# A change to a kernel

A Trainium2 kernel in raw Bass. Each change is traced through the code before it is run; then its result is given, and at the end why.

## The inputs

From the reference program:

~~~python
kernel_name = 'mk_xattn_seq_d4_seqx_r4_45b73f'
~~~

The reference program's inputs, by name, type and shape:

~~~text
x: float32 [8, 512, 256]
ctx_1024: float32 [8, 512, 256]
mask_BxSxS2_bk0: bool [8, 512, 512]
mask_SxS_bk1: bool [512, 512]
L0_xattn_qn_w: float32 [256]
L0_xattn_qn_b: float32 [256]
L0_xattn_cn_w: float32 [256]
L0_xattn_cn_b: float32 [256]
L0_xattn_n2_w: float32 [256]
L0_xattn_n2_b: float32 [256]
L0_xattn_q_w: float32 [256, 256]
L0_xattn_kv_w: float32 [256, 512]
L0_xattn_proj_w: float32 [256, 256]
L0_xattn_proj_b: float32 [256]
L0_xattn_fc1_w: float32 [256, 1024]
L0_xattn_fc1_b: float32 [1024]
L0_xattn_fc2_w: float32 [1024, 256]
L0_xattn_fc2_b: float32 [256]
L1_xattn_ca_qw: float32 [256, 256]
L1_xattn_ca_qb: float32 [256]
L1_xattn_ca_kw: float32 [256, 256]
L1_xattn_ca_kb: float32 [256]
L1_xattn_ca_vw: float32 [256, 256]
L1_xattn_ca_vb: float32 [256]
L1_xattn_ca_ow: float32 [256, 256]
L1_xattn_ca_ob: float32 [256]
L1_xattn_sa_qw: float32 [256, 256]
L1_xattn_sa_qb: float32 [256]
L1_xattn_sa_kw: float32 [256, 256]
L1_xattn_sa_kb: float32 [256]
L1_xattn_sa_vw: float32 [256, 256]
L1_xattn_sa_vb: float32 [256]
L1_xattn_sa_ow: float32 [256, 256]
L1_xattn_sa_ob: float32 [256]
L1_xattn_w1: float32 [256, 1024]
L1_xattn_b1: float32 [1024]
L1_xattn_w2: float32 [1024, 256]
L1_xattn_b2: float32 [256]
L1_xattn_ln1_g: float32 [256]
L1_xattn_ln1_b: float32 [256]
L1_xattn_ln2_g: float32 [256]
L1_xattn_ln2_b: float32 [256]
L1_xattn_ln3_g: float32 [256]
L1_xattn_ln3_b: float32 [256]
L2_xattn_ln1_g: float32 [256]
L2_xattn_ln1_b: float32 [256]
L2_xattn_w_qkv: float32 [768, 256]
L2_xattn_w_prj1: float32 [256, 256]
L2_xattn_b_prj1: float32 [256]
L2_xattn_ln2_g: float32 [256]
L2_xattn_ln2_b: float32 [256]
L2_xattn_w_q: float32 [256, 256]
L2_xattn_w_kv: float32 [512, 256]
L2_xattn_w_prj2: float32 [256, 256]
L2_xattn_b_prj2: float32 [256]
L2_xattn_ln3_g: float32 [256]
L2_xattn_ln3_b: float32 [256]
L2_xattn_w_fc1: float32 [1024, 256]
L2_xattn_b_fc1: float32 [1024]
L2_xattn_w_fc2: float32 [256, 1024]
L2_xattn_b_fc2: float32 [256]
L3_xattn_wq: float32 [256, 1024]
L3_xattn_wk: float32 [256, 1024]
L3_xattn_wv: float32 [256, 1024]
L3_xattn_wo: float32 [1024, 256]
L3_xattn_norm_w: float32 [256]
~~~

## The kernel

This version passes the check below. Parts that the changes do not touch are left out, as marked.

~~~python
from contextlib import ExitStack
import numpy as np
import concourse.bass as bass
from concourse import mybir
P = 128
B = 8
S = 512
D = 256
C = D // P
T = S // P
H = 16
DH = D // H
DL = 64
HL = H * DL
# ... lines 15 to 19 left out
NP = H // 2
PAIRS = B * NP
QC = S // DL
# ... lines 23 to 34 left out
CAUSAL = 3
# ... lines 36 to 42 left out
def uses_at(text):
    return [(int(names[0]), use) for names in (part.split() for part in text.split(",")) for use in names[1:]]
def columns_of(use):
    return slice(HALF * int(use[2]), HALF * (int(use[2]) + 1)) if use[2:] else slice(0, S)
# ... lines 47 to 52 left out
NXT_USES = {True: uses_at("6 x0, 7 x1, 9 q0, 16 k0, 21 q1, 23 k1, 24 m0, 27 v0, 29 v1"),
            False: uses_at("6 x0, 7 x1, 9 q00, 10 q01, 11 k00, 13 k01, 21 q10, 23 q11, 25 k10, 26 m0, 27 k11, 29 v0, 31 v1")}
# ... lines 55 to 60 left out
        last = [(0, 1, 1)] + 3 * [(1, 1, 0)] if out > IN_BLOCK else 4 * [(0, 0, 0)]
# ... lines 62 to 72 left out
class Body:
    def __init__(self, prev, cur, nxt, count_masks=False):
# ... lines 75 to 91 left out
        self.order = {(who, u): i for i, (_, who, u) in enumerate(self.uses)}
    def maxima(self):
        n, steps = LEADS[self.mlp] if self.cur is not None else 2 * STEPS, []
        for i, counts in enumerate(maxima_plan(self.mlp, self.out)):
            if self.cur is None and i < STEPS // 2:
                steps.append(([], [], []))
                continue
            step = []
            for k in counts:
                pairs = range(n, n + k)
                n += k
                step.append([divmod(at, 2 * STEPS) for at in pairs if at < 2 * STEPS or self.nxt is not None])
            steps.append(tuple(step))
# ... lines 105 to 109 left out
def tail_extras(n, kt):
    b, m = divmod(n, NP)
    names = []
    if kt == 0 and n + 2 < PAIRS:
        names.append(f"q{n + 2}")
    if kt == 1 and n + 2 < PAIRS:
# ... lines 116 to 132 stand in the diff
class Place:
    def __init__(self, body, before, step=0, i=0):
        self.body, self.before, self.step, self.i = body, before, step, i
    def fills(self, who, use):
        return self.i * self.step + (self.before + self.body.order[who, use])
    def start(self):
        return self.i * self.step + self.before
    def named(self, who, begins):
        return [use for _, owner, use in self.body.uses if owner == who and use.startswith(begins)]
# ... lines 142 to 145 left out
def schedule():
    out = [(0, [(Body(None, None, 0), None, None, 0)])]
    for s in range(5):
        out.append((0, [(Body(s - 1 if s else None, s, s), B - 1, 0, 1)]))
        out.append((B // 2 - 1, [(Body(s, s, s), o - 1, o, o + 1) for o in (1, 2)]))
        out.append((0, [(Body(s, s, s + 1 if s < 4 else None, count_masks=s == 1), B - 2, B - 1, 0)]))
    out.append((0, [(Body(4, None, None), B - 1, None, None)]))
    return out
def with_leads(parts):
    bodies = [body for _, part in parts for body, *_ in part]
    for body, after in zip(bodies, bodies[1:]):
        body.out = LEADS[after.mlp]
    return parts
SCHEDULE = with_leads(schedule())
FILLS = sum(len(body.uses) * max(turns, 1) for turns, bodies in SCHEDULE for body, *_ in bodies)
# ... lines 161 to 165 left out
for _s in BIASED:
    VECS[f"kb{_s}"] = C
    for _n in ("q", "k"):
        VECS[f"{_n}0_{_s}"] = VECS[f"{_n}1_{_s}"] = C
VECS["k0"] = VECS["k1"] = VECS["mine0"] = VECS["mine1"] = 1
# ... lines 171 to 201 left out
def build(nc, x, ctx, ctxT, maskB, maskBT, maskS, maskST, vecs, wa, wm1, wm2, w5, eye, tri, triT, out):
    with ExitStack() as stack:
        def sb(name, shape, dt=F32):
            return stack.enter_context(nc.sbuf_tensor(name, shape, dt))
        def ps(name, shape):
            return stack.enter_context(nc.psum_tensor(name, shape, F32))
        def semaphore(name):
            return stack.enter_context(nc.semaphore(name))
        sem = {n: semaphore(n) for n in PER[0]}
        small_full = semaphore("small_full")
        small_read = semaphore("small_read")
        tail_small_full = [semaphore(f"tail_small_full{i}") for i in range(2)]
        tail_small_read = [semaphore(f"tail_small_read{i}") for i in range(2)]
        consts_in = semaphore("consts_in")
        consts_set = semaphore("consts_set")
        qkv_in = semaphore("qkv_in")
        wo_in = semaphore("wo_in")
        wm_in = semaphore("wm_in")
        w5_in = semaphore("w5_in")
        maskS_in = semaphore("maskS_in")
        pensS = semaphore("pensS")
        valid_set = semaphore("valid_set")
        valid_out = semaphore("valid_out")
        valid_in = semaphore("valid_in")
        tail_set = semaphore("tail_set")
        tail_x_in = [semaphore(f"tail_x_in{i}") for i in range(2)]
        tail_c_in = [semaphore(f"tail_c_in{i}") for i in range(2)]
        tail_stats = semaphore("tail_stats")
        tail_moments = semaphore("tail_moments")
        tail_variance = semaphore("tail_variance")
        tail_rstd = semaphore("tail_rstd")
        tail_normed = semaphore("tail_normed")
        tail_s_full = semaphore("tail_s_full")
        tail_s_read = semaphore("tail_s_read")
# ... lines 236 to 242 stand in the diff
            return u.b * PER[u.s][name] + (AHEAD.get(name, 0) + B * sum(PER[i][name] for i in range(u.s)) + k)
        def wait_taken(eng, place, who, use):
            eng.wait_ge(small_read, place.fills(who, use) + 2)
        def walk(eng, run):
            before = 0
            for turns, bodies in SCHEDULE:
                step = sum(len(body.uses) for body, *_ in bodies)
                def one_turn(i, before):
                    for body, *bs in bodies:
                        units = [None if st is None else Unit(st, 2 * i + o if turns else o, o % 2)
                                 for st, o in zip((body.prev, body.cur, body.nxt), bs)]
                        run(Place(body, before, step if turns else 0, i), *units)
                        before += len(body.uses)
                if turns:
                    with eng.Fori(0, turns) as i:
                        one_turn(i, before)
                else:
                    one_turn(0, before)
                before += step * max(turns, 1)
                yield before
            assert before == FILLS
        def tail_bank(name):
            return TAIL_AT[name] % 2
        def tail_fills(name):
            return TAIL_AT[name] // 2
        x_mid = nc.dram_tensor("x_mid", (B, S, D), F32).ap()
        o_mid = nc.dram_tensor("o_mid", (2, G, P, S), F32).ap()
        r_mid = nc.dram_tensor("r_mid", (2, G, 4, S), F32).ap()
        valid_mid = nc.dram_tensor("valid_mid", (1, S), F32).ap()
        xw = sb("xw", [P, T, D])
        xe = sb("xe", [P, T, D])
        xn = sb("xn", [P, T, D])
        hT = sb("hT", [P, C, S])
        cT = sb("cT", [P, C, S])
        gel = sb("gel", [P, FC, S])
        gel_flat = gel[:].rearrange("p m n -> p (m n)")
        stats = sb("stats", [P, 2, T, 6])
        mom = sb("mom", [P, 2, T, 2])
        var = sb("var", [P, 4, T])
        rstd = sb("rstd", [P, 2, T])
# ... lines 283 to 290 stand in the diff
        oN = sb("oN", [P, 4, S])
        sums = sb("sums", [P, DL])
        rsum = sb("rsum", [P, 2, DL])
        nmb4 = sb("nmb4", [P, G, T, P], BF16)
        pens = sb("pens_sb", [P, 3, T * S], BF16)
        log_limit = sb("log_limit", [P, 1])
        valid = sb("valid", [P, S])
        valid64 = sb("valid64", [P, DL])
        vtmp = sb("vtmp", [P, S])
        Wqkv = sb("Wqkv", [P, N_QKV])
        Wo = sb("Wo", [P, N_WO])
        W1 = sb("W1", [P, C, FF])
        W2 = sb("W2", [P, FC, D])
        vec = sb("vec", [P, NVEC])
        v_row = Wqkv[:, 3 * C * D:]
        o_row, z_row = Wo[:, C * D:(C + 1) * D], Wo[:, (C + 1) * D:]
# ... lines 307 to 318 stand in the diff
        oT = out5[:, 1, 0:2 * S].rearrange("p (a n) -> p a n", a=2)
        pensM = [pens[:, 0, :], pens[:, 1, :]]
        pensE = [pens[:, 2, :], out5[:, 1, 6 * S:8 * S].bitcast(BF16)]
        lims = [parts[:, i * T * S:(i + 1) * T * S] for i in range(2)]
        masks = out5[:, 1, 2 * S:4 * S].bitcast(U8).rearrange("p (a n) -> p a n", a=2)
        cw = gel_flat[:, 0:T * D].rearrange("p (t d) -> p t d", t=T)
        cn = gel_flat[:, T * D:2 * T * D].rearrange("p (t d) -> p t d", t=T)
        hM = out5[:, 1, 4 * S:6 * S].rearrange("p (c n) -> p c n", c=C)
        oC, rB = oN[:, 0:C, :], oN[:, C:2 * C, :]
# ... lines 328 to 350 stand in the diff
            return tiles[u.parity if u.s == 0 else 0]
        def rows_of(j):
            return slice(32 * j, 32 * (j + 1))
        psS_both = ps("psS", [P, 2, S])
        psT_all = ps("psT", [P, 4, S])
        psS = [psS_both[:, i, :] for i in range(2)]
        psT = [psT_all[:, i, :] for i in range(4)]
        psO = ps("psO", [P, S])
        small = ps("small", [P, S])
        psO5 = [psO[:], psT[2]]
        tail_small = [small[:], psT[3]]
        block = stack.enter_context(nc.Block())
        @block.sync
        def _(sp):
# ... lines 365 to 372 left out
            def gather_outputs(u):
# ... lines 374 to 376 left out
                sp.dma_start(sums[:], strips[:, :, DH, :].rearrange("g j (q n) -> g j q n", n=DL)).then_inc(sem["sums_in"], 16)
                for c in range(C):
                    for a in range(2):
                        g = 2 * c + a
                        sp.dma_start(oC[DL * a:DL * (a + 1), c, :], strips[g, :, 0:DH, :]).then_inc(sem["o_in"], 16)
            def spread_recips(u):
                sp.wait_ge(sem["recip"], count("recip", u, PER[u.s]["recip"]))
                sp.dma_start(r_mid[u.parity].rearrange("g j (q n) -> (g j q) n", n=DL), rsum[:, 0, :]).then_inc(sem["recip_out"], 16)
                sp.wait_ge(sem["recip_out"], count("recip_out", u, 16))
                for c in range(C):
                    rows = r_mid[u.parity, 2 * c:2 * c + 2].rearrange("a j n -> (a j) n")
                    rows = bass.AP(tensor=rows.tensor, offset=rows.offset, ap=[list(rows.ap[0]), [0, DH], list(rows.ap[1])])
                    sp.dma_start(rB[:, c, :], rows).then_inc(sem["recip_in"], 16)
            def store(place, u):
                dst = tokens(at_row(x_mid, u))
                wait_taken(sp, place, "prev", "z" if u.s in MLP else place.last("prev", "y"))
                sp.dma_start(dst, xe[:]).then_inc(sem["x_out"], 16)
# ... lines 394 to 435 left out
            for dst, src in ((vec[:], vecs), (ident[:], eye), (trif[:, 0], tri), (trif[:, 1], triT)):
                sp.dma_start(dst, src).then_inc(consts_in, 16)
# ... lines 438 to 441 left out
            for n, _ in enumerate(walk(sp, body)):
                s, kind = divmod(n - 1, 3)
                if n >= 1 and s < 5 and kind == 0:
                    if s:
                        sp.wait_ge(sem["x_out"], AHEAD["x_out"] + 16 * B * s)
# ... lines 447 to 454 left out
                if n == 6:
# ... lines 456 to 459 left out
                    sp.dma_start(valid64[:], copies.rearrange("h (q n) -> h q n", n=DL)).then_inc(valid_in, 16)
            sp.wait_ge(sem["x_out"], AHEAD["x_out"] + 16 * B * 5)
            for b in range(B):
# ... lines 463 to 465 left out
                if b >= 2:
                    name = f"k{NP * (b - 1) - 1}"
                    sp.wait_ge(tail_small_full[tail_bank(name)], tail_fills(name) + 1)
                sp.dma_start(c5[b % 2], ctxT[b].rearrange("(c p) n -> p c n", p=P)).then_inc(tail_c_in[b % 2], 16)
                if b == 0:
                    for i, dst in enumerate((Wq5[:], Wk5, Wv5, Wo5)):
                        sp.dma_start(dst, w5[i].rearrange("p (c n) -> p c n", c=NP if i == 3 else C)).then_inc(w5_in, 16)
                if b >= 1:
                    name = f"y{b - 1}_{T - 1}"
                    sp.wait_ge(tail_small_read[tail_bank(name)], tail_fills(name) + 2)
                    sp.dma_start(tokens(out[b - 1]), x5[(b - 1) % 2][:]).then_inc(out_stored, 16)
            name = f"y{B - 1}_{T - 1}"
            sp.wait_ge(tail_small_read[tail_bank(name)], tail_fills(name) + 2)
            sp.dma_start(tokens(out[B - 1]), x5[(B - 1) % 2][:]).then_inc(out_stored, 16)
            sp.wait_ge(out_stored, 16 * B)
        @block.tensor
        def _(pe):
# ... lines 483 to 496 left out
            def max_scores(place, u, i, k, ahead):
                g, qt = divmod(i, T)
# ... lines 499 to 513 left out
            def exp_scores(place, u, i):
                g, kt = divmod(i, T)
                c, a, q = g // 2, g % 2, u.parity
                q0 = kt * P if u.s == CAUSAL else 0
# ... lines 518 to 536 left out
            def outputs(place, u, i):
                g, kt = divmod(i, T)
                q0 = kt * P if u.s == CAUSAL else 0
# ... lines 540 to 550 left out
            def fill(place, who, use, prev, cur, nxt):
                u = {"prev": prev, "cur": cur, "nxt": nxt}[who]
                dst = small
# ... lines 554 to 560 left out
                if kind == "k" and use == place.first(who, "k0") and u.s not in OWN_KEYS and u.s:
# ... lines 562 to 564 left out
                if kind == "q" and use == place.first(who, "q0"):
# ... lines 566 to 570 left out
                if kind in "xch":
                    last = transposes(dst, int(use[1]), cn if kind == "c" else xn)
                elif kind in "qkv":
                    keys = hT if u.s in OWN_KEYS else cT
                    i = int(use[1])
                    if kind == "v":
                        last = token_major(dst, tiles_of(use), keys, C, wv)
                    else:
                        last = projection(dst, wq if kind == "q" else wk, slice(i * P, (i + 1) * P), hT if kind == "q" else keys,
                                          columns_of(use))
                elif kind == "m":
                    for qt in range(T):
                        last = nc.tensor.matmul(dst[:, qt * P:(qt + 1) * P], nmb4[:, int(use[1]), qt, :], identb[:],
                                                start=True, stop=True)
                elif kind == "y":
                    last = token_major(dst, tiles_of(use), oC, C, wo)
                else:
                    for kt in range(T):
                        last = nc.tensor.matmul(dst[:], onesb[:], pensE[0][:, kt * S:(kt + 1) * S], start=kt == 0, stop=kt == T - 1)
                last.then_inc(small_full, 1)
            def hidden(place, u, m):
                if m >= 2:
                    pe.wait_ge(sem["f_read"], count("f_read", u, m - 1))
                for c in range(C):
                    if m == 0:
                        pe.wait_ge(small_read, place.fills("prev", f"h{c}") + 2)
                    last = nc.tensor.matmul(psT[m % 2], W1[:, c, m * P:(m + 1) * P], hM[:, c, :], start=c == 0, stop=c == C - 1)
                last.then_inc(sem["f_full"], 1)
            def from_hidden(place, u, t, part):
                if t == 0 and part == 0:
                    pe.wait_ge(sem["f_read"], count("f_read", u, FC))
                dst = psT[2] if t < 2 else small[:]
                for m in range(FC // 2 * part, FC // 2 * (part + 1)):
                    last = nc.tensor.matmul(dst[:, (t % 2) * D:(t % 2 + 1) * D], gel[:, m, t * P:(t + 1) * P], W2[:, m, :],
                                            start=m == 0, stop=m == FC - 1)
                if t == 1 and part:
                    last.then_inc(sem["z_full"], 1)
                if t == 3 and part:
                    last.then_inc(small_full, 1)
            def mlp(place, u, cur, nxt):
# ... lines 611 to 620 left out
                for t in range(T):
                    for part in range(2):
                        from_hidden(place, u, t, part)
                        maximum_next(FC + 2 * t + part)
            def body(place, prev, cur, nxt):
# ... lines 626 to 629 left out
                for i, (before, beside, after) in enumerate(place.body.maxima()):
                    late = place.body.at(2 * i + 1)
                    long = any(use in ("q0", "q1", "k0", "k1", "w") for _, use in late)
                    after_mlp = place.body.mlp and i == MLP_AFTER + 1
                    maxima(before)
# ... lines 635 to 658 left out
            for n, _ in enumerate(walk(pe, body)):
                s, kind = divmod(n - 1, 3)
# ... lines 661 to 664 left out
            def tail_fill(name):
                bank = tail_bank(name)
                dst = tail_small[bank]
                kind = name[0]
                i, part = (int(k) for k in (name[1:] + "_0").split("_")[:2])
                if kind == "x":
                    pe.wait_ge(tail_normed, i + 1)
                if kind == "q" and i % NP == 0:
                    for c in range(C):
                        done = f"x{i // NP}_{c}"
# ... lines 675 to 682 stand in the diff
                    pe.wait_ge(tail_o_scaled, NP * (i + 1))
                pe.wait_ge(tail_small_read[bank], tail_fills(name) + 1)
                if kind == "x":
                    last = transposes(dst, part, xn)
                elif kind in "qk":
                    b, m = divmod(i, NP)
                    last = projection(dst, Wq5 if kind == "q" else Wk5, slice(m * P, (m + 1) * P), hT if kind == "q" else c5[b % 2])
                elif kind == "v":
                    t, half = divmod(part, 2)
# ... lines 692 to 700 stand in the diff
                else:
                    last = token_major(dst, (part,), o5[i % 2], NP, Wo5)
                last.then_inc(tail_small_full[bank], 1)
            def tail_max_scores(at):
                n, qt = divmod(at, T)
                if qt == 0:
                    for name in (f"q{n}", f"k{n}"):
                        pe.wait_ge(tail_small_read[tail_bank(name)], tail_fills(name) + 2)
# ... lines 709 to 716 stand in the diff
                if kt == 0:
                    name = f"m{n}"
                    pe.wait_ge(tail_small_read[tail_bank(name)], tail_fills(name) + 2)
# ... lines 720 to 752 stand in the diff
                tail_exp_scores(at)
                if at + T + 1 < T * PAIRS:
                    tail_max_scores(at + T + 1)
# ... lines 756 to 764 stand in the diff
            for name in TAIL_END:
                tail_fill(name)
        @block.scalar
        def _(act):
            def exponentials(u, i, nth):
                pair = 1 - nth if u.s in MASKED else nth
                q0 = (i % T) * P if u.s == CAUSAL else 0
# ... lines 772 to 774 left out
                two = slice(2 * pair, 2 * pair + 2)
                nc.scalar.activation(probs[:, i % 2, two, q0:S], psT_all[:, two, q0:S], ACT.Exp, scale=float(DH) ** -0.5)\
                    .then_inc(sem["exp_done"], 1)
            def take_outputs(u, g):
# ... lines 779 to 781 left out
                nc.scalar.activation(oT[:, g % 2, :], psO[:], ACT.Copy).then_inc(sem["o_out"], 1)
            def take(place, who, use, prev, cur, nxt):
# ... lines 784 to 794 left out
                elif kind in "qk":
                    for a in range(2):
                        if u.s in BIASED:
                            bias = v_(f"{kind}{a}_{u.s}", c)
                        else:
                            bias = 0.0 if kind == "q" else v_(f"k{a}")
                        last = nc.scalar.activation((Qf if kind == "q" else Kf)[:, u.parity, a, c, tokens], src[:, tokens], ACT.Identity,
# ... lines 802 to 806 left out
            def maximum_penalties(u):
                return nc.scalar.activation(masking(pensM, u), masks[:, 0, :], ACT.Copy, scale=-BIG)
            def score_penalties(u):
                return nc.scalar.activation(masking(pensE, u), masks[:, 1, :], ACT.Copy, scale=-BIG)
            def limits(u):
                return nc.scalar.activation(masking(lims, u), masks[:, 1, :], ACT.Exp, bias=log_limit[:, 0:1], scale=-2.0 * LOG_LIMIT)
            def gelus(u):
                for m in range(FC):
                    act.wait_ge(sem["f_full"], count("f_full", u, m + 1))
                    nc.scalar.activation(gel[:, m, :], psT[m % 2], ACT.Gelu, bias=v_(f"f{u.s}", m)).then_inc(sem["f_read"], 1)
            def body(place, prev, cur, nxt):
                for slot in range(SLOTS):
                    i, half = divmod(slot, 2)
                    if half == 0 and cur is not None:
# ... lines 821 to 826 left out
                    if half == 0 and i % T == 0 and i and cur is not None:
# ... lines 828 to 838 left out
            nc.scalar.activation(identb[:], ident[:], ACT.Copy)
            nc.scalar.activation(tri_row[:, S - P:S], trif[:, 0], ACT.Copy)
            nc.scalar.activation(trib[:], trif[:], ACT.Copy).then_inc(consts_set, 1)
            for n, _ in enumerate(walk(act, body)):
                if n == 4:
                    act.wait_ge(maskS_in, 32)
                    maximum_penalties(Unit(2, 0, 0))
                    score_penalties(Unit(2, 0, 0))
                    limits(Unit(2, 0, 0)).then_inc(pensS, 1)
# ... lines 848 to 854 stand in the diff
                act.wait_ge(tail_small_full[bank], tail_fills(name) + 1)
# ... lines 856 to 884 stand in the diff
                for t in tiles:
                    last = nc.vector.bn_stats(stats[:, k, t, :], src[:, t, :])
                return last
            def aggregate(k):
# ... lines 889 to 891 left out
            def halves(part):
                return range(2 * part, 2 * part + 2)
            def before_attention(u, src, n, part):
                last = token_moments(0, src, halves(part))
                if part == 0:
# ... lines 897 to 901 left out
            def normalise(k, src, dst, tiles=range(T), centre=True):
                for t in tiles:
                    r = rstd[:, k, t:t + 1]
                    if centre:
                        last = nc.vector.tensor_scalar(dst[:, t, :], src[:, t, :], mom[:, k, t, 0:1], r, ALU.subtract, ALU.mult)
                    else:
                        last = nc.vector.tensor_scalar(dst[:, t, :], src[:, t, :], r, None, ALU.mult)
                return last
            def maximum(u, i, k):
                g, qt = divmod(i, T)
                n = (qt + 1) * P if u.s == CAUSAL else S
                row = MAX_ROW[g % 2] + DL * (1 - k)
                dve.wait_ge(sem["s_full"], count("s_full", u, 2 * i + k + 1))
                if reads(u.s) == 2:
                    penalty = tri_row[:, S - n:S] if u.s == CAUSAL else masking(pensM, u)[:, qt * S:(qt + 1) * S]
# ... lines 917 to 921 left out
                    for e in range(2):
                        at = row + 32 * e
                        nc.vector.tensor_tensor_reduce(junk[:, e, 0:n], psS[e][:, 0:n], penalty, 1.0, -3.0e38,
                                                       ALU.add, ALU.max, nmb4[:, g, qt, at:at + 1]).then_inc(sem["s_read"], 1)
                else:
                    nc.vector.tensor_reduce(nmb4[:, g, qt, row:row + 33:32], psS_both[:, :, 0:n], AX, ALU.max)\
# ... lines 928 to 935 left out
            def take(place, who, use, prev, cur, nxt):
# ... lines 937 to 942 left out
                if kind == "v":
                    for i, t in enumerate(tiles_of(use)):
                        dst = V[:, u.parity, t, :, 0:DH]
                        values = src[:, i * D:(i + 1) * D].rearrange("p (h d) -> p h d", h=H)
                        if u.s in BIASED:
                            last = nc.vector.tensor_tensor(dst, values, v_row.rearrange("p (h d) -> p h d", h=H), ALU.add)
                        else:
                            last = nc.vector.tensor_copy(dst, values)
                elif kind == "h":
                    c = int(use[1])
                    last = nc.vector.tensor_scalar(hM[:, c, :], src[:], v_(f"gm{u.s}", c), v_(f"bm{u.s}", c), ALU.mult, ALU.add)
                elif kind == "m":
                    g = int(use[1])
                    with_max = Qf[:, u.parity, g % 2, g // 2, :]
                    last = nc.vector.tensor_tensor(with_max, with_max, src[:], ALU.subtract)
                elif kind == "y":
# ... lines 959 to 963 left out
                    last = nc.vector.tensor_tensor(xs, xs, values, ALU.add)
                else:
                    last = nc.vector.tensor_scalar(valid[:], src[:], 1.0 / BIG, float(S), ALU.mult, ALU.add)
                last.then_inc(small_read, 1)
                if kind == "w":
                    dve.wait_ge(small_read, place.fills(who, use) + 2)
                    nc.vector.tensor_scalar(vtmp[:], valid[:], 1.0, None, ALU.min).then_inc(valid_set, 1)
                    dve.wait_ge(valid_set, 1)
                    nc.vector.reciprocal(valid[:], vtmp[:]).then_inc(valid_set, 1)
                    dve.wait_ge(valid_set, 2)
                    nc.vector.tensor_tensor(valid[:], valid[:], vtmp[:], ALU.mult).then_inc(valid_set, 1)
            def reciprocals(u):
                dve.wait_ge(sem["sums_in"], count("sums_in", u, 16))
                if u.s != 2:
                    nc.vector.reciprocal(rsum[:, 0, :], sums[:]).then_inc(sem["recip"], 1)
                    return
                nc.vector.reciprocal(rsum[:, 1, :], sums[:]).then_inc(sem["recip"], 1)
                dve.wait_ge(sem["recip"], count("recip", u, 1))
                nc.vector.tensor_tensor(rsum[:, 0, :], rsum[:, 1, :], valid64[:], ALU.mult).then_inc(sem["recip"], 1)
            def take_hidden(place, u, k):
                src = (psT[2], small[:])[k]
# ... lines 985 to 990 left out
                nc.vector.tensor_tensor(xs, xs, src.rearrange("p (t n) -> p t n", t=2), ALU.add)\
# ... lines 992 to 1039 left out
            def body(place, prev, cur, nxt):
# ... lines 1041 to 1044 left out
                for i, (before, beside, after) in enumerate(place.body.maxima()):
# ... lines 1046 to 1048 left out
                    maxima(before)
# ... lines 1050 to 1052 left out
                    maxima(beside)
                    between(place, 2 * i + 1, prev, nxt)
                    for who, use in place.body.at(2 * i + 1):
                        take(place, who, use, prev, cur, nxt)
                    maxima(after)
# ... lines 1058 to 1064 stand in the diff
            nc.vector.memset(nmb4[:], 0.0).then_inc(consts_set, 1)
            nc.vector.memset(scratch[:, 2:3], 0.0).then_inc(sem["x_out"], AHEAD["x_out"])
            nc.vector.memset(scratch[:, 0:1], 0.0).then_inc(small_read, 1)
            for i in range(2):
                nc.vector.memset(scratch[:, i + 4:i + 5], 0.0).then_inc(tail_small_read[i], 1)
            dve.wait_ge(consts_in, 16 * 4)
            dve.wait_ge(consts_set, 3)
            for n, _ in enumerate(walk(dve, body)):
                if n == 5:
                    dve.wait_ge(pensS, 1)
                if n == 7:
                    dve.wait_ge(valid_in, 16)
# ... lines 1077 to 1100 stand in the diff
                nc.vector.tensor_reduce(nmb[n % 2][:, qt, 0:P:DL], psS_both[:], AX, ALU.max, negate=True).then_inc(tail_s_read, 1)
            def tail_moments_of(b):
                dve.wait_ge(tail_x_in[b % 2], 16 * (b // 2 + 1))
                token_moments(0, x5[b % 2], range(T)).then_inc(tail_stats, 1)
                dve.wait_ge(tail_stats, b + 1)
                nc.vector.memset(scratch[:, 3:4], 0.0)
                aggregate(0).then_inc(tail_moments, 1)
            def tail_normalise(b):
                dve.wait_ge(tail_rstd, b + 1)
# ... lines 1110 to 1119 stand in the diff
                tail_take(name)
            for at in range(T + 1):
                tail_maximum(at)
# ... lines 1123 to 1136 stand in the diff
        def _(pool):
            def rsqrt(u, n):
                pool.wait_ge(sem["moments"], count("moments", u, n))
                nc.gpsimd.tensor_tensor(var[:, 0, :], mom[:, 0, :, 1], eps[:, 0, :], ALU.add).then_inc(sem["variance"], 1)
                pool.wait_ge(sem["variance"], count("variance", u, n))
                nc.gpsimd.tensor_tensor(rstd[:, 0, :], var[:, 0, :], mhalf[:], ALU.pow).then_inc(sem["rstd"], 1)
            def rsqrt_mlp(u):
                pool.wait_ge(sem["moments_m"], count("moments_m", u, 1))
                nc.gpsimd.tensor_tensor(var[:, 3, :], mom[:, 1, :, 1], eps[:, 0, :], ALU.add).then_inc(sem["variance_m"], 1)
                pool.wait_ge(sem["variance_m"], count("variance_m", u, 1))
                nc.gpsimd.tensor_tensor(rstd[:, 1, :], var[:, 3, :], mhalf[:], ALU.pow).then_inc(sem["rstd_m"], 1)
            def bias_x(r):
                for t in range(T):
                    last = nc.gpsimd.tensor_tensor(xe[:, t, :], xe[:, t, :], r, ALU.add)
                return last
            def q_low(place, u, c):
                wait_taken(pool, place, "nxt", place.last("nxt", f"q{c}"))
                nc.gpsimd.tensor_tensor(var[:, 1 + c, :], mhalf[:], mhalf[:], ALU.mult)
                nc.gpsimd.tensor_copy(Qb[:, u.parity, :, c, :], Qf[:, u.parity, :, c, :]).then_inc(sem["q_low"], 1)
            def scale(u):
                pool.wait_ge(sem["o_in"], count("o_in", u, 64))
                pool.wait_ge(sem["recip_in"], count("recip_in", u, 32))
                nc.gpsimd.tensor_tensor(oC, oC, rB, ALU.mult).then_inc(sem["o_scaled"], 1)
# ... lines 1160 to 1178 left out
            def tail_rsqrt(b):
                pool.wait_ge(tail_moments, b + 1)
                nc.gpsimd.tensor_tensor(var[:, 1, :], mom[:, 0, :, 0], mom[:, 0, :, 0], ALU.mult).then_inc(tail_variance, 1)
                pool.wait_ge(tail_variance, 3 * b + 1)
                nc.gpsimd.tensor_tensor(var[:, 2, :], mom[:, 0, :, 1], var[:, 1, :], ALU.add).then_inc(tail_variance, 1)
                pool.wait_ge(tail_variance, 3 * b + 2)
# ... lines 1185 to 1199 stand in the diff
            pool.wait_ge(consts_set, 3)
            pool.wait_ge(consts_in, 16 * 4)
# ... lines 1202 to 1213 stand in the diff
def columns(v):
    return v.reshape(-1, P).T
def grouped(w):
    return w.reshape(C, 4, 2, DH, -1).transpose(0, 2, 1, 3, 4).reshape(D, -1)
def one_parity(v, a, at_max):
    rows = np.zeros((D // 32, 32), v.dtype)
    rows[:, DH * a:DH * (a + 1)] = v.reshape(-1, 32)[:, DH * a:DH * (a + 1)]
    rows[:, MAX_ROW[a]] = at_max
    return rows.reshape(D)
def kernel(**inputs):
# ... lines 1224 to 1253 left out
    for e in range(2):
        for i, n in ((1, "ca"), (2, "sa")):
            vectors[f"q{e}_{i}"] = one_parity(L1[f"{n}_qb"], e, 0.0)
            vectors[f"k{e}_{i}"] = one_parity(L1[f"{n}_kb"], e, 1.0)
# ... lines 1258 to 1261 left out
    arrays = {
# ... lines 1263 to 1266 left out
        "wm1": np.stack([in_chunks(w).reshape(P, C, FF) for w, _ in mlps]),
        "wm2": np.stack([in_chunks(w).reshape(P, FC, D) for _, w in mlps]),
# ... lines 1269 to 1274 left out
    out = nc.dram_tensor("out", (B, S, D), F32, kind="ExternalOutput").ap()
# ... lines 1276 to 1278 left out
~~~

## The check

Each version is built for the chip and then run in the instruction-level simulator with its race detector on. The run must end, and the outputs must be finite and agree with the reference within bounds. A version can fail by a data race, a semaphore race, a deadlock, NaN or inf, wrong values, a read of memory that it has not written, or a refusal by the build. The simulator fills memory that was never written with NaN and refuses most reads of bytes that still belong to an earlier tile.

## Change 1, to the kernel above

~~~diff
--- before.py
+++ after.py
@@ -116,17 +116,17 @@
         names.append(f"k{n + 2}")
     if kt == 1 and m == 5 and b + 1 < B:
         names += [f"x{b + 1}_{c}" for c in range(C)]
-    if kt == 2 and n:
-        names.append(f"s{n - 1}")
     if kt == 3 and n + 1 < PAIRS:
         names.append(f"m{n + 1}")
-    if kt >= 2 and m in (1, 2) and b:
-        names.append(f"y{b - 1}_{2 * m + kt - 4}")
-    if kt >= 2 and 3 <= m < 7 and b + 1 < B:
-        names.append(f"v{b + 1}_{2 * m + kt - 8}")
+    if kt == 3 and 1 <= m <= T and b:
+        names.append(f"y{b - 1}_{m - 1}")
+    if kt == 2 and m < T:
+        names.append(f"v{b}_{2 * m + 1}")
+    if kt == 2 and m >= T and b + 1 < B:
+        names.append(f"v{b + 1}_{2 * (m - T)}")
     return names
-TAIL_FIRST = [f"x0_{c}" for c in range(C)] + ["q0", "k0", "q1", "k1"] + [f"v0_{i}" for i in range(2 * T)] + ["m0"]
-TAIL_END = [f"s{PAIRS - 1}"] + [f"y{B - 1}_{t}" for t in range(T)]
+TAIL_FIRST = [f"x0_{c}" for c in range(C)] + ["q0", "k0", "q1", "k1"] + [f"v0_{2 * t}" for t in range(T)] + ["m0"]
+TAIL_END = [f"y{B - 1}_{t}" for t in range(T)]
 TAIL = TAIL_FIRST + [name for at in range(PAIRS * T) for name in tail_extras(*divmod(at, T))] + TAIL_END
 TAIL_AT = {name: i for i, name in enumerate(TAIL)}
 assert len(TAIL_AT) == len(TAIL)
@@ -236,7 +236,9 @@
         tail_st_full = semaphore("tail_st_full")
         tail_exp_done = semaphore("tail_exp_done")
         tail_pv_done = semaphore("tail_pv_done")
-        tail_summed = semaphore("tail_summed")
+        tail_o_out = semaphore("tail_o_out")
+        tail_sums_out = semaphore("tail_sums_out")
+        tail_recip = semaphore("tail_recip")
         tail_o_scaled = semaphore("tail_o_scaled")
         out_stored = semaphore("out_stored")
         def count(name, u, k):
@@ -283,8 +285,8 @@
         eps = sb("eps", [P, 2, T])
         mhalf = sb("mhalf", [P, T])
         scratch = sb("scratch", [P, 16])
-        parts = sb("parts", [P, 8 * S + P], BF16)
-        low5 = sb("low5", [P, 2, 8 * S])
+        parts = sb("parts", [P, 8 * S], BF16)
+        low5 = sb("low5", [P, 2 * 8 * S])
         out5 = sb("out5", [P, 2, 8 * S])
         V = sb("V", [P, 2, T, H, 32])
         probs = sb("probs", [P, 2, 4, S])
@@ -307,12 +309,11 @@
         ident = sb("ident", [P, P])
         identb = sb("identb", [P, P], BF16)
         onesb = sb("onesb", [P, P], BF16)
-        onesf = sb("onesf", [P, DL])
         trib = sb("trib", [P, 2, P], BF16)
         tri_row = sb("tri_row", [P, S], BF16)
         trif = probs[:, 0, 0, 0:2 * P].rearrange("p (a n) -> p a n", a=2)
-        Qf = low5[:, 0].rearrange("p (u a c n) -> p u a c n", u=2, a=2, c=C)
-        Kf = low5[:, 1].rearrange("p (u a c n) -> p u a c n", u=2, a=2, c=C)
+        Qf = low5[:, 0:8 * S].rearrange("p (u a c n) -> p u a c n", u=2, a=2, c=C)
+        Kf = low5[:, 8 * S:16 * S].rearrange("p (u a c n) -> p u a c n", u=2, a=2, c=C)
         Qb = out5[:, 0, 0:4 * S].bitcast(BF16).rearrange("p (u a c n) -> p u a c n", u=2, a=2, c=C)
         Kb = out5[:, 0, 4 * S:6 * S].bitcast(BF16).rearrange("p (u c n) -> p u c n", u=2, c=C)
         junk = out5[:, 0, 6 * S:8 * S].rearrange("p (a n) -> p a n", a=2)
@@ -328,23 +329,29 @@
         Wq5, Wk5 = W1, W2[:].rearrange("p a b -> p (a b)").rearrange("p (c n) -> p c n", c=C)
         Wv5 = pens[:, 0:2].rearrange("p a b -> p (a b)").bitcast(F32).rearrange("p (c n) -> p c n", c=C)
         Wo5 = gel_flat[:, 0:NP * D].rearrange("p (m n) -> p m n", m=NP)
-        V5 = [low5[:, i].rearrange("p (t n) -> p t n", t=T) for i in range(2)]
+        V5 = low5[:, 0:T * NP * 3 * DL].rearrange("p (t m n) -> p t m n", t=T, m=NP)
         o5 = [out5[:, i].rearrange("p (m n) -> p m n", m=NP) for i in range(2)]
         P5 = [probs[:].rearrange("p a j n -> p (a j) n")[:, 2 * i:2 * i + 2, :] for i in range(T)]
-        pacc = [oN[:, 2 * i:2 * i + 2, :] for i in range(2)]
+        o_raw, o_sum = ([oN[:, 2 * k + i, :] for i in range(2)] for k in range(2))
         V_flat = V[:].rearrange("p a t h d -> p (a t h d)")
-        Q5 = [V_flat[:, i * S:(i + 1) * S] for i in range(3)]
-        K5 = [V_flat[:, i * S:(i + 1) * S] for i in range(3, 6)]
+        of_heads = [V_flat[:, i * S:(i + 1) * S] for i in range(8)] + [gel_flat[:, i * S:(i + 1) * S] for i in range(4, 8)]
+        K5 = [of_heads[2 * i:2 * i + 2] for i in range(3)]
+        Q5 = [of_heads[2 * i + 6:2 * i + 8] for i in range(3)]
         qb5 = [parts[:, i * S:(i + 1) * S] for i in range(2)]
         kb5 = [parts[:, i * S:(i + 1) * S] for i in range(2, 4)]
-        mrows = [parts[:, i * S:(i + 1) * S] for i in range(4, 6)]
         nmb_flat = parts[:, 6 * S:8 * S]
         nmb = [nmb_flat[:, i * S:(i + 1) * S].rearrange("p (t n) -> p t n", t=T) for i in range(2)]
-        pick_max = parts[:, 8 * S:8 * S + P]
         x5 = [xw, xe]
         c5 = [cT[:], Wqkv[:, 0:C * S].rearrange("p (c n) -> p c n", c=C)]
         wq, wk, wv = (Wqkv[:, i * C * D:(i + 1) * C * D].rearrange("p (c n) -> p c n", c=C) for i in range(3))
         wo = Wo[:, 0:C * D].rearrange("p (c n) -> p c n", c=C)
+        def rows5(j):
+            return slice(DL * j, DL * (j + 1))
+        def with_ones(kt, h):
+            return V5[:, kt, h // 2, DL * (h % 2):DL * (h % 2 + 2)]
+        def pairs5(kt, half):
+            at = V5[:, kt, 4 * half:4 * half + 4, :].rearrange("p m (a n) -> p m a n", a=3)
+            return at[:, :, 0:3:2, :]
         def v_(name, i=0):
             return vec[:, VCOL[name] + i:VCOL[name] + i + 1]
         def masking(tiles, u):
@@ -675,8 +682,6 @@
                         pe.wait_ge(tail_small_read[tail_bank(done)], tail_fills(done) + 2)
                 if kind in "kv":
                     pe.wait_ge(tail_c_in[(i // NP if kind == "k" else i) % 2], 16 * ((i // NP if kind == "k" else i) // 2 + 1))
-                if kind == "s":
-                    pe.wait_ge(tail_summed, 3 * i + 3)
                 if kind == "m":
                     pe.wait_ge(tail_s_read, T * (i + 1))
                 if kind == "y":
@@ -692,9 +697,6 @@
                     for c in range(C):
                         last = nc.tensor.matmul(dst, c5[i % 2][:, c, t * P:(t + 1) * P], Wv5[:, c, half * S:(half + 1) * S],
                                                 start=c == 0, stop=c == C - 1)
-                elif kind == "s":
-                    for j in range(2):
-                        last = nc.tensor.matmul(dst[DL * j:DL * (j + 1), :], onesf[:], pacc[i % 2][:, j, :], start=True, stop=True)
                 elif kind == "m":
                     for qt in range(T):
                         last = nc.tensor.matmul(dst[:, qt * P:(qt + 1) * P], nmb[i % 2][:, qt, :], identb[:], start=True, stop=True)
@@ -709,8 +711,8 @@
                 if at:
                     pe.wait_ge(tail_s_read, at)
                 for j in range(2):
-                    rows = slice(DL * j, DL * (j + 1))
-                    last = nc.tensor.matmul(psS[j], qb5[n % 2][rows, qt * P:(qt + 1) * P], kb5[n % 2][rows, :], start=True, stop=True)
+                    rows = rows5(j)
+                    last = nc.tensor.matmul(psS[1 - j], qb5[n % 2][rows, qt * P:(qt + 1) * P], kb5[n % 2][rows, :], start=True, stop=True)
                 last.then_inc(tail_s_full, 1)
             def tail_exp_scores(at):
                 n, kt = divmod(at, T)
@@ -720,33 +722,28 @@
                 if at:
                     pe.wait_ge(tail_exp_done, at)
                 for j in range(2):
-                    rows = slice(DL * j, DL * (j + 1))
-                    nc.tensor.matmul(psT[j], K5[n % 3][rows, kt * P:(kt + 1) * P], Q5[n % 3][rows, :], start=True, stop=False)
-                for j in range(2):
-                    rows = slice(DL * j, DL * (j + 1))
-                    last = nc.tensor.matmul(psT[j], pick_max[rows, :], mrows[n % 2][rows, :], start=False, stop=True)
+                    last = nc.tensor.matmul(psT[j], K5[n % 3][j][:, kt * P:(kt + 1) * P], Q5[n % 3][j], start=True, stop=True)
                 last.then_inc(tail_st_full, 1)
             def tail_outputs(at):
                 n, kt = divmod(at, T)
                 b, m = divmod(n, NP)
                 pe.wait_ge(tail_exp_done, at + 1)
-                if kt == 0 and n >= 2:
-                    pe.wait_ge(tail_o_scaled, n - 1)
+                if kt == 0 and n:
+                    pe.wait_ge(tail_o_out, n)
+                    pe.wait_ge(tail_sums_out, n)
                 for j in range(2):
-                    h = 2 * m + j
-                    last = nc.tensor.matmul(psO5[n % 2][DL * j:DL * (j + 1), :], V5[b % 2][:, kt, h * DL:(h + 1) * DL],
-                                            P5[kt][:, j, :], start=kt == 0, stop=kt == T - 1)
+                    last = nc.tensor.matmul(psO5[j], with_ones(kt, 2 * m + j), P5[kt][:, j, :], start=kt == 0, stop=kt == T - 1)
                 last.then_inc(tail_pv_done, 1)
             pe.wait_ge(w5_in, 16 * 4)
             pe.wait_ge(small_read, FILLS + 1)
-            pe.wait_ge(tail_set, 2)
+            pe.wait_ge(tail_set, 3)
             for name in TAIL_FIRST[:-1]:
                 tail_fill(name)
             for at in range(T + 1):
                 tail_max_scores(at)
             tail_fill(TAIL_FIRST[-1])
-            for i in range(2 * T):
-                name = f"v0_{i}"
+            for t in range(T):
+                name = f"v0_{2 * t}"
                 pe.wait_ge(tail_small_read[tail_bank(name)], tail_fills(name) + 2)
             for at in range(T * PAIRS):
                 n, kt = divmod(at, T)
@@ -756,9 +753,10 @@
                 for name in tail_extras(n, kt):
                     tail_fill(name)
                 if at:
-                    if at % (T * NP) == 1:
-                        for i in range(2 * T):
-                            name = f"v{n // NP}_{i}"
+                    if at > 1 and at % (T * T) == 1:
+                        half = at // (T * T) % 2
+                        for t in range(T):
+                            name = f"v{n // NP}_{2 * t + half}"
                             pe.wait_ge(tail_small_read[tail_bank(name)], tail_fills(name) + 2)
                     tail_outputs(at - 1)
             tail_outputs(T * PAIRS - 1)
@@ -848,7 +846,7 @@
             def tail_take(name):
                 kind = name[0]
                 i, part = (int(k) for k in (name[1:] + "_0").split("_")[:2])
-                if kind in "sy" or (kind == "v" and part % 2):
+                if kind == "y" or (kind == "v" and part % 2):
                     return
                 bank = tail_bank(name)
                 src = tail_small[bank]
@@ -856,29 +854,45 @@
                 if kind == "x":
                     last = nc.scalar.activation(hT[:, part, :], src[:], ACT.Copy, scale=v_("g5", part))
                 elif kind == "q":
-                    nc.scalar.activation(Q5[i % 3], src[:], ACT.Copy)
+                    for j in range(2):
+                        nc.scalar.activation(Q5[i % 3][j][rows5(j)], src[rows5(j)], ACT.Copy)
                     last = nc.scalar.activation(qb5[i % 2], src[:], ACT.Copy)
                 elif kind == "k":
-                    nc.scalar.activation(K5[i % 3], src[:], ACT.Copy)
+                    for j in range(2):
+                        nc.scalar.activation(K5[i % 3][j][rows5(j)], src[rows5(j)], ACT.Copy)
                     last = nc.scalar.activation(kb5[i % 2], src[:], ACT.Copy)
                 elif kind == "v":
-                    last = nc.scalar.activation(V5[i % 2][:, part // 2, 0:S], src[:], ACT.Copy)
+                    if i:
+                        act.wait_ge(tail_pv_done, T * (NP * i - T))
+                    last = nc.scalar.activation(pairs5(part // 2, 0), src[:].rearrange("p (m a n) -> p m a n", m=4, a=2), ACT.Copy)
                 else:
-                    last = nc.scalar.activation(mrows[i % 2], src[:], ACT.Copy)
+                    for j in range(2):
+                        last = nc.scalar.activation(Q5[i % 3][j][rows5(1 - j)], src[rows5(1 - j)], ACT.Copy)
                 last.then_inc(tail_small_read[bank], 1)
             def tail_exponentials(at):
                 n, kt = divmod(at, T)
                 act.wait_ge(tail_st_full, at + 1)
                 if n:
                     act.wait_ge(tail_pv_done, at - T + 1)
-                    act.wait_ge(tail_summed, 3 * (n - 1) + max(kt, 1))
                 nc.scalar.activation(P5[kt], psT_all[:, 0:2, :], ACT.Exp).then_inc(tail_exp_done, 1)
+            def tail_sums(n):
+                act.wait_ge(tail_pv_done, T * (n + 1))
+                if n >= 2:
+                    act.wait_ge(tail_recip, n - 1)
+                for j in range(2):
+                    last = nc.scalar.activation(o_sum[n % 2][rows5(j)], psO5[j][rows5(1 - j)], ACT.Copy)
+                last.then_inc(tail_sums_out, 1)
+            act.wait_ge(tail_set, 3)
             for name in TAIL_FIRST:
                 tail_take(name)
             for at in range(T * PAIRS):
+                n, kt = divmod(at, T)
                 tail_exponentials(at)
-                for name in tail_extras(*divmod(at, T)):
+                for name in tail_extras(n, kt):
                     tail_take(name)
+                if kt == 0 and n:
+                    tail_sums(n - 1)
+            tail_sums(PAIRS - 1)
         @block.vector
         def _(dve):
             def token_moments(k, src, tiles):
@@ -1058,7 +1072,6 @@
                     if place.body.mlp and i == MLP_AFTER:
                         mlp(place, prev, cur, nxt)
             nc.vector.memset(V[:], 1.0)
-            nc.vector.memset(onesf[:], 1.0)
             nc.vector.memset(onesb[:], 1.0)
             nc.vector.memset(tri_row[:, 0:S - P], 0.0)
             nc.vector.memset(log_limit[:], LOG_LIMIT)
@@ -1077,24 +1090,34 @@
             def tail_take(name):
                 kind = name[0]
                 i, part = (int(k) for k in (name[1:] + "_0").split("_")[:2])
-                if kind not in "svy" or (kind == "v" and part % 2 == 0):
+                if kind not in "vy" or (kind == "v" and part % 2 == 0):
                     return
                 bank = tail_bank(name)
                 src = tail_small[bank]
                 dve.wait_ge(tail_small_full[bank], tail_fills(name) + 1)
                 if kind == "v":
-                    nc.vector.tensor_copy(V5[i % 2][:, part // 2, S:2 * S], src[:]).then_inc(tail_small_read[bank], 1)
-                elif kind == "y":
+                    if i:
+                        dve.wait_ge(tail_pv_done, T * NP * i)
+                    nc.vector.tensor_copy(pairs5(part // 2, 1), src[:].rearrange("p (m a n) -> p m a n", m=4, a=2)).then_inc(tail_small_read[bank], 1)
+                else:
                     xs = x5[i % 2][:, part, :]
                     nc.vector.tensor_tensor(xs, xs, src[:, 0:D], ALU.add).then_inc(tail_small_read[bank], 1)
-                else:
-                    b, m = divmod(i, NP)
-                    if i:
-                        dve.wait_ge(tail_o_scaled, i)
-                    nc.vector.reciprocal(vtmp[:], src[:]).then_inc(tail_small_read[bank], 1)
-                    dve.wait_ge(tail_small_read[bank], tail_fills(name) + 2)
-                    dve.wait_ge(tail_pv_done, T * (i + 1))
-                    nc.vector.tensor_tensor(o5[b % 2][:, m, :], psO5[i % 2], vtmp[:], ALU.mult).then_inc(tail_o_scaled, 1)
+            def tail_take_outputs(n):
+                dve.wait_ge(tail_pv_done, T * (n + 1))
+                if n >= 2:
+                    dve.wait_ge(tail_o_scaled, n - 1)
+                for j in range(2):
+                    last = nc.vector.tensor_copy(o_raw[n % 2][rows5(j)], psO5[j][rows5(j)])
+                last.then_inc(tail_o_out, 1)
+            def tail_scale(n):
+                b, m = divmod(n, NP)
+                dve.wait_ge(tail_sums_out, n + 1)
+                if n:
+                    dve.wait_ge(tail_o_scaled, n)
+                nc.vector.reciprocal(vtmp[:], o_sum[n % 2]).then_inc(tail_recip, 1)
+                dve.wait_ge(tail_recip, n + 1)
+                dve.wait_ge(tail_o_out, n + 1)
+                nc.vector.tensor_tensor(o5[b % 2][:, m, :], o_raw[n % 2], vtmp[:], ALU.mult).then_inc(tail_o_scaled, 1)
             def tail_maximum(at):
                 n, qt = divmod(at, T)
                 dve.wait_ge(tail_s_full, at + 1)
@@ -1110,10 +1133,16 @@
                 normalise(0, x5[b % 2], xn, centre=False).then_inc(tail_normed, 1)
             dve.wait_ge(sem["x_out"], AHEAD["x_out"] + 16 * B * 5)
             nc.vector.memset(nmb_flat, 0.0)
-            nc.vector.memset(pick_max, 0.0).then_inc(tail_set, 1)
-            dve.wait_ge(tail_set, 1)
-            nc.vector.memset(parts[0:1, 8 * S:8 * S + P], 1.0)
-            nc.vector.memset(parts[DL:DL + 1, 8 * S:8 * S + P], 1.0).then_inc(tail_set, 1)
+            nc.vector.memset(V5[:, :, :, DL:2 * DL], 1.0).then_inc(tail_set, 1)
+            for i in range(3):
+                for j in range(2):
+                    last = nc.vector.memset(K5[i][j][rows5(1 - j)], 0.0)
+            last.then_inc(tail_set, 1)
+            dve.wait_ge(tail_set, 2)
+            for i in range(3):
+                for j in range(2):
+                    last = nc.vector.memset(K5[i][j][DL * (1 - j):DL * (1 - j) + 1], 1.0)
+            last.then_inc(tail_set, 1)
             tail_moments_of(0)
             tail_normalise(0)
             for name in TAIL_FIRST:
@@ -1123,14 +1152,20 @@
             for at in range(T * PAIRS):
                 n, kt = divmod(at, T)
                 b, m = divmod(n, NP)
+                if kt == 1 and n:
+                    tail_take_outputs(n - 1)
                 if at + T + 1 < T * PAIRS:
                     tail_maximum(at + T + 1)
                 for name in tail_extras(n, kt):
                     tail_take(name)
+                if kt == 2 and n:
+                    tail_scale(n - 1)
                 if m == 4 and kt == 0 and b + 1 < B:
                     tail_moments_of(b + 1)
                 if m == 4 and kt == 2 and b + 1 < B:
                     tail_normalise(b + 1)
+            tail_take_outputs(PAIRS - 1)
+            tail_scale(PAIRS - 1)
             for name in TAIL_END:
                 tail_take(name)
         @block.gpsimd
@@ -1185,15 +1220,6 @@
                 nc.gpsimd.tensor_tensor(var[:, 0, :], var[:, 2, :], eps[:, 1, :], ALU.add).then_inc(tail_variance, 1)
                 pool.wait_ge(tail_variance, 3 * b + 3)
                 nc.gpsimd.tensor_tensor(rstd[:, 0, :], var[:, 0, :], mhalf[:], ALU.pow).then_inc(tail_rstd, 1)
-            def tail_sum(n, kt):
-                pool.wait_ge(tail_exp_done, T * n + kt + 1)
-                if kt == 1 and n >= 2:
-                    name = f"s{n - 2}"
-                    pool.wait_ge(tail_small_full[tail_bank(name)], tail_fills(name) + 1)
-                if kt > 1:
-                    pool.wait_ge(tail_summed, 3 * n + kt - 1)
-                before = P5[0] if kt == 1 else pacc[n % 2]
-                nc.gpsimd.tensor_tensor(pacc[n % 2], before, P5[kt], ALU.add).then_inc(tail_summed, 1)
             nc.gpsimd.memset(eps[:, 0, :], LN_EPS)
             nc.gpsimd.memset(eps[:, 1, :], RMS_EPS)
             nc.gpsimd.memset(mhalf[:], -0.5).then_inc(consts_set, 1)
@@ -1202,12 +1228,8 @@
             for _ in walk(pool, body):
                 pass
             tail_rsqrt(0)
-            for n in range(PAIRS):
-                b, m = divmod(n, NP)
-                for kt in range(1, T):
-                    if m == 4 and kt == 1 and b + 1 < B:
-                        tail_rsqrt(b + 1)
-                    tail_sum(n, kt)
+            for b in range(1, B):
+                tail_rsqrt(b)
 def in_chunks(w):
     k, n = w.shape
     return w.reshape(k // P, P, n).transpose(1, 0, 2).reshape(P, -1)
~~~

### Trace

1. Hunks in order.
 - `tail_extras`: `s` fills go. `y{b-1}_{m-1}` is now at kt 3, m 1..4. The odd `v{b}` parts are at kt 2, m 0..3, and the even `v{b+1}` parts at kt 2, m 4..7. `TAIL_FIRST` and `TAIL_END` shrink.
 - Semaphores: `tail_summed` goes; `tail_o_out`, `tail_sums_out` and `tail_recip` come.
 - Buffers: `parts` shrinks, `low5` becomes flat, `onesf` goes. `V5` is one [P,4,8,192] tile. `K5`/`Q5` are per head in `V_flat` and `gel_flat`. `o_raw`/`o_sum` lie in `oN`.
 - PE: score banks swapped, K=128 exponent scores, outputs with a ones block, new waits for V halves.
 - ACT: per-head row copies, `tail_sums`, waits before V.
 - DVE: `tail_take_outputs`, `tail_scale`, new memsets.
 - Pool: `tail_sum` goes; `tail_rsqrt` runs in a plain loop.

2. Buffers and bounds. `V5` takes 4*8*192 = 6144 of the 8192 columns of `low5`. `V_flat` has 2*4*16*32 = 4096 columns, so 8 slots of 512; `gel_flat[:, 4*S:8*S]` gives 4 more. `K5` uses slots 0..5 and `Q5` slots 6..11. `Wo5` is `gel_flat[:, 0:2048]`, and slot 8 starts at 2048, so they are disjoint. In the tail `parts` holds qb5, kb5 and nmb only, and `nmb_flat` ends at 8*S. SBUF use shrinks.

3. Are the new scores right? Head j has q and k in `rows5(j)`. `K5[i][j]` holds 0 in `rows5(1 - j)`, with 1.0 in row `DL*(1-j)`. The maximum of bank 0 lands in nmb column 0 and that of bank 1 in column 64. Head j is scored into `psS[1 - j]`, so head 0's negated maximum sits in column 64, hence row 64 of the `m` fill. The ACT copy `Q5[i % 3][j][rows5(1 - j)]` for j=0 takes rows 64..127, where row 64 meets the 1.0. For j=1 row 0 meets the 1.0. The offsets match.

4. Is the output split right? `with_ones(kt, h)` for the even head gives [V, ones], so values are in rows 0..63 and sums in 64..127. For the odd head it is [ones, V]. `o_raw` takes `rows5(j)` and `o_sum` takes `rows5(1-j)` into `rows5(j)`. Both match. DVE and ACT may read one bank together here, psO for instance, but DVE reads partitions 0..63 and ACT 64..127. The Trainium skill's PSUM page says different quadrants of one bank can be accessed at once; the collision suspicion closes there.

5. Initialisation. DVE sets the ones in `V5` (tail_set 1), zeroes K5 (2), waits 2, writes the 1.0 rows (3). PE and ACT both `wait_ge(tail_set, 3)`. The ones columns are never overwritten, since `pairs5` takes `0:3:2`. The Q5 rows are all written by the `q` and `m` takes before `tail_exp_scores`, which waits for `m{n}`; `tail_max_scores` waited for q and k.

6. Slot reuse of Q5/K5. `q{n+2}` writes the slot of n-1 at at=4n. Its PE fill follows `tail_exp_scores(4n)`, after all of n-1's scores, and TensorE matmuls complete in order. `m{n+1}` goes to the slot of n-2, also finished.

7. V5 single buffering. ACT writes half 0 of batch i after `tail_pv_done` ≥ 4*(8i-4); for i=1 that is 16, all outputs of pairs 0..3. DVE writes half 1 after 32*i. PE waits at at=17 (half 1, v0 odd, the last made at at=14) and at=33 (half 0, v1 even, the last made at at=30). Those close. `c5[b % 2]` is read by `v{b}_7` at m=3, before the last k of that batch at m=5, which gates the next load.

8. Output handshakes. PE issues outputs(4n) in iteration 4n+1 after `tail_o_out` ≥ n and `tail_sums_out` ≥ n. DVE runs `tail_take_outputs(n-1)` first in iteration 4n+1; its pv_done of 4n comes from PE iteration 4n. ACT runs `tail_sums(n-1)` in iteration 4n, behind the same count. For n=1: outputs(3) in PE iteration 4 gives 4, ACT copies, DVE copies, outputs(4) goes. `tail_scale(n-1)` follows at 4n+2. `vtmp` is guarded by `tail_o_scaled` ≥ n, `o_sum` by `tail_recip`, `o_raw` by `tail_o_scaled`. No cycle here.

9. Pool. `tail_rsqrt(b)` waits `tail_moments` ≥ b+1, and DVE runs moments of b+1 only after `tail_normalise(b)` in its own order. Dropping the sums from Pool leaves nobody waiting on `tail_summed`; every such wait is removed.

10. The moved y fills: does the x buffer free itself in time? `x5 = [xw, xe]`, so batch 2 uses the buffer of batch 0. The sync loop, in iteration b=1, ends with `name = f"y{b - 1}_{T - 1}"`, that is y0_3, and `sp.wait_ge(tail_small_read[...], tail_fills(name) + 2)` before storing `x5[0]`. The start of iteration b=2, where the x load stands, is left out (463 to 465); but a load of batch 2 into `x5[0]` has to follow that store, since y0_* are added into `x5[0]` and stored from it.
 y0_3 is emitted with b=1, `kt == 3`, m-1=3, so m=4: n=12, at=51. Previously it came at m=2, kt=3: at=43.

11. When does DVE ask for batch 2? The unchanged line `if m == 4 and kt == 0 and b + 1 < B: tail_moments_of(b + 1)` fires at n=12, at=48, with argument 2. It does `dve.wait_ge(tail_x_in[b % 2], 16 * (b // 2 + 1))`: `tail_x_in[0]` ≥ 32, the second load into that buffer. The addition of y0_3 is DVE's own `tail_take` at at=51, later on the same in-order queue. So DVE waits for the x load, the SP queue waits for y0_3's read count, and y0_3's read is behind DVE's wait. The old order had y0_3 at at=43, before 48.

12. Could another increment release it? `tail_small_read[bank]` for y0_3 needs `tail_fills + 2`; each fill of that bank needs the previous one read, and the later fills come after y0_3. PE cannot run ahead either: its max_scores need `tail_s_read` from DVE. For b=0 the same place asks only for `tail_x_in[1]` ≥ 16, the first load of xe, at the start of sync iteration 1, before the wait for y0_3. So the stop is at batch 1's pair 4, on every schedule.

13. Weighing. The layouts, row offsets, V guards and output handshakes close, and no earlier race or illegal operand was found. The certain fault is the cycle of steps 10 to 12: DVE at at=48 waits for the load of x for batch 2, which is behind the store needing y0_3, which DVE takes only at at=51. The forecast is a deadlock; the only unseen part is the exact text of the x load.

Verdict before the run: it deadlocks (chance of passing: 3 in 100).

### Result

The version deadlocked.

~~~text
DeadlockException: Deadlock detected!
simulate(): machine quiescent with 26 timeline(s) still parked — deadlock:
  core 0 I-1071: parked on SemWait { wait: SyncWait { sync_type: semaphore, id: 141, ant_name: Some("tail_small_read0"), wait_mode: sem_ge_imm, wait_value: Some(36), wait_reg: None }, receive_overhead_ns: 0 }
  core 0 I-12508: parked on SemWait { wait: SyncWait { sync_type: semaphore, id: 169, ant_name: Some("tail_o_out"), wait_mode: sem_ge_imm, wait_value: Some(12), wait_reg: None }, receive_overhead_ns: 12 }
  core 0 I-20231: parked on SemWait { wait: SyncWait { sync_type: semaphore, id: 166, ant_name: Some("tail_st_full"), wait_mode: sem_ge_imm, wait_value: Some(51), wait_reg: None }, receive_overhead_ns: 4 }
  core 0 I-27540: parked on SemWait { wait: SyncWait { sync_type: semaphore, id: 155, ant_name: Some("tail_x_in0"), wait_mode: sem_ge_imm, wait_value: Some(32), wait_reg: None }, receive_overhead_ns: 7 }
[cut]
~~~

## Trying a fix

Steps 10 to 12 found it. `tail_small_read0` at 36 is sync's wait for y0_3 (entry 68 of `TAIL`, 68 // 2 + 2); `tail_x_in0` at 32 is DVE's `tail_moments_of(2)`. The repair must emit y0_3 before at=48; starting the y fills at m=0 does so.

~~~diff
--- before.py
+++ after.py
@@ -119,6 +119,6 @@
     if kt == 3 and n + 1 < PAIRS:
         names.append(f"m{n + 1}")
-    if kt == 3 and 1 <= m <= T and b:
-        names.append(f"y{b - 1}_{m - 1}")
+    if kt == 3 and m < T and b:
+        names.append(f"y{b - 1}_{m}")
     if kt == 2 and m < T:
         names.append(f"v{b}_{2 * m + 1}")
~~~

y0_3 now comes at at=47, so its read precedes DVE's request at 48. The new risk is the first y fill: at m=0, kt 3 it needs `tail_o_scaled` at NP * b, and DVE's `tail_scale(n - 1)` supplies that at kt 2, from outputs issued at kt 0. The number of fills is unchanged, and every engine follows `TAIL`. A hidden fault after the former stop remains possible, but the V guards and the tail end recount cleanly. Chance of passing: 85 in 100.

The patched version passed the check.

The run confirms that taking y0_3 before the request for batch 2 cures the cycle; it was not run on a chip. The patch gives up only the later start: the y fills take pairs 0 to 3, and y0_3 stands one iteration before the request. "The repair must emit y0_3 before at=48" is too strong: a take within at=48 would also come ahead of the request, since DVE takes the fills of an iteration before it calls `tail_moments_of`. That was not run.

## Why change 1 failed

An in-order engine may not wait for a load that is queued behind a store needing a later instruction of that same engine. The rule follows from the two-buffer `x5`, the sync queue's order and DVE's own order. Before the change the last y fill of a batch came a whole pair ahead of the request for moments, and that order let the wait for the load be met. A chip would hang too: the semaphore counts cannot be met.

The trace in hindsight. The forecast was right, by the true cause. Steps 10 to 12 decided it, and their slots recount correctly. The result bears out what step 10 inferred about the left-out x load, which step 13 kept open: DVE and SP are parked on the two waits that step 11 pairs. The message shows PE parked on `tail_o_out` ≥ 12, which DVE would give at at=49; the `tail_s_read` of step 12 would hold PE one iteration later. The layouts and guards closed in steps 2 to 9 are kept by the patched version, which passed; that pass settles nothing about a chip.

To carry over. When work is moved to a later slot of an in-order engine's schedule, compare its new slot with every wait on that engine for a load that reuses the same buffer, following the store and load queue for a middle batch, since the first batch or two meet no reuse.
